# A change to a kernel

A Trainium2 kernel in raw Bass. Each change is traced through the code before it is run; then its result is given, and at the end why.

## The inputs

From the reference program:

~~~python
kernel_name = 'mk_vit_tower_d1_tok_img1024_r4_97afcf'
~~~

The reference program's inputs, by name, type and shape:

~~~text
x: float32 [16, 256, 256, 1]
L0_tok_Wa: float32 [1024, 1]
L0_tok_ba: float32 [1]
L0_tok_Wd1: float32 [3072, 3]
L0_tok_bd1: float32 [3]
L0_tok_Wd2: float32 [12288, 3]
L0_tok_bd2: float32 [3]
L0_tok_Wd3: float32 [49152, 3]
L0_tok_bd3: float32 [3]
L0_attn_W1: float32 [256, 768]
L0_attn_b1: float32 [768]
L0_attn_Wp: float32 [256, 256]
L0_attn_bp: float32 [256]
L0_ffn_Wp1: float32 [256, 128]
L0_ffn_bp1: float32 [128]
L0_ffn_Wp2: float32 [128, 8]
L0_ffn_bp2: float32 [8]
L0_ffn_W1: float32 [8, 256, 512]
L0_ffn_b1: float32 [8, 512]
L0_ffn_W2: float32 [8, 512, 256]
L0_ffn_b2: float32 [8, 256]
L0_ffn_Wo: float32 [256, 256]
L0_ffn_bo: float32 [256]
~~~

## The kernel

This version passes the check below. Parts that the changes do not touch are left out, as marked.

~~~python
from contextlib import ExitStack
import numpy as np
import concourse.bass as bass
from concourse import mybir
F32 = mybir.dt.float32
F32R = mybir.dt.float32r
BF16 = mybir.dt.bfloat16
U32 = mybir.dt.uint32
ALU = mybir.AluOpType
ACT = mybir.ActivationFunctionType
AX = mybir.AxisListType.X
P = 128
B, S, E = 16, 256, 256
H, D = 16, 16
NX, FF, NAV = 8, 512, 128
TT, CH, FT = S // P, E // P, FF // P
EPS = 1e-5
BLK = S // 8
IPT = P // BLK
TILES = B // IPT
UPI = 2
HU = H // UPI
UNITS = B * UPI
GH = 4
SLOTS = 6
KQ = SLOTS * D
KM = KQ + 2
RING = 4
BIG = -1.0e6
# ... lines 30 to 37 stand in the diff
    bounce = nc.dram_tensor("bounce", [RING, 2, 3, P, S], BF16).ap()
    with ExitStack() as ctx:
        def sb(name, shape, dt=F32):
            return ctx.enter_context(nc.sbuf_tensor(name, shape, dt))
        def sem(name):
            return ctx.enter_context(nc.semaphore(name))
        S1 = ctx.enter_context(nc.psum_tensor("S1", [P, 1536], F32))
        S2 = ctx.enter_context(nc.psum_tensor("S2", [P, 1536], F32))
        PO = ctx.enter_context(nc.psum_tensor("PO", [P, 512], F32))
        PM = ctx.enter_context(nc.psum_tensor("PM", [P, 512], F32))
        hN = sb("hN", [P, B * TT, E])
# ... lines 49 to 55 stand in the diff
        ve = sb("ve", [P, 2, TT])
        rstd = sb("rstd", [P, 2, TT])
        xn = sb("xn", [P, 2, TT, E])
        xTH = sb("xTH", [P, 2, CH, S], F32R)
        xTL = sb("xTL", [P, 2, CH, S], F32R)
        idx8 = sb("idx8", [B // 2, 2, 8], U32)
# ... lines 62 to 64 left out
        def sb(name, shape, dt=F32):
            return early.enter_context(nc.sbuf_tensor(name, shape, dt))
        QP = sb("QP", [P, RING, HU, S], BF16)
        KP = sb("KP", [P, RING, HU, S], BF16)
        arena = sb("arena", [P, ARENA])
        cur = [0]
        def carve(n):
            a = arena[:, cur[0]:cur[0] + n]
            cur[0] += n
            return a
        w1H = sb("w1H", [P, CH, 3, E], F32R)
        w1L = sb("w1L", [P, CH, 3, E], F32R)
        w1_sb = QP[:, :, :, :].rearrange("p r h t -> p (r h t)")[:, 0:2 * CH * 3 * E].bitcast(F32).rearrange(
            "p (c o e) -> p c o e", c=CH, o=3)
# ... lines 79 to 82 left out
        QF = sb("QF", [P, 2, 2, S])
        QR = sb("QR", [P, 2, 2, S])
        QB = sb("QB", [P, 2, 2, 3, S], BF16)
        Va = sb("Va", [P, 2, TT, H, D, 2])
        PT = sb("PT", [P, 2, 1536])
        OS = sb("OS", [P, 2, 2, S])
        AU = sb("AU", [P, 2, S])
        SC = sb("SC", [P, 2, S])
        AC = sb("AC", [P, RING, S])
# ... lines 92 to 119 stand in the diff
        wH = late("wH", CH * FF + FT * E)
        wL = late("wL", CH * FF + FT * E)
# ... lines 122 to 128 left out
        cur[0] = 0
        def carve(n):
            a = farena[:, cur[0]:cur[0] + n]
            cur[0] += n
            return a
# ... lines 134 to 155 left out
        gact = carve(B)
        logit = carve(NX)
# ... lines 158 to 182 stand in the diff
        s_rstd = sem("s_rstd")
        s_xn = sem("s_xn")
# ... lines 185 to 188 left out
        s_w1 = sem("s_w1")
        s_d = sem("s_d")
        s_qa = sem("s_qa")
# ... lines 192 to 254 left out
        def need(eng, s, v):
            if not isinstance(v, int) or v > 0:
                eng.wait_ge(s, v)
        def h_row(n, tt):
            return hN[:, bass.ds(n * TT + tt, 1), :].rearrange("p o e -> p (o e)")
        def bcast(ap, shape):
            return ap.to_broadcast(shape)
        FIRST, LAST = -3 * UPI, UNITS + 1
        LOOP0, LOOPS = 4, 5
# ... lines 264 to 270 stand in the diff
                    body(it * 4 + (LOOP0 + k), it * 2 + (LOOP0 + k) // 2, k, it + LOOP0 // RING)
            for u in range(ROUTE0, UNITS - 1):
# ... lines 273 to 276 left out
        def images(eng, body, count, done=0):
# ... lines 278 to 280 left out
            with eng.Fori(max(done // 2, 1), turns) as it:
                for b in range(2):
                    body(it * 2 + b, b, it)
            for n in range(turns * 2, count):
# ... lines 285 to 328 stand in the diff
            return not isinstance(n, int) or 0 <= n < B
        def y_ps(b):
# ... lines 331 to 356 stand in the diff
                    select(u, 0)
                if unit_ok(w):
                    need(pool, s_hi, w + 1)
                    need(pool, s_lo, w - 1)
                    pool.tensor_tensor(QR[:, odd, :, :], QF[:, odd, :, :], QB[:, odd, :, 0, :],
                                       ALU.subtract).then_inc(s_r1, 1)
                if unit_ok(u):
                    select(u, 1)
                if unit_ok(w):
                    need(pool, s_mid, w + 1)
                    pool.tensor_tensor(QB[:, odd, :, 2, :], QR[:, odd, :, :], QB[:, odd, :, 1, :],
                                       ALU.subtract).then_inc(s_lo, 1)
                if not odd and image_ok(n + 3):
                    b = (k // 2 + 3) % 2
                    need(pool, s_stat, (n + 4) * TT)
                    pool.sem_inc(s_turn, 1)
                    pool.tensor_scalar(ve[:, b, :], mv[:, b, :, 1], EPS, None, ALU.add).then_inc(s_dev, 1)
                    need(pool, s_dev, n + 4)
                    pool.tensor_tensor(rstd[:, b, :], ve[:, b, :], half[:, :], ALU.pow).then_inc(s_rstd, 1)
                if odd and image_ok(n + 3):
                    need(pool, s_xn, (n + 4) * TT)
                    for tt in range(TT):
                        a = h_row(n + 3, tt)
                        pool.tensor_tensor(a, a, bp_sb[:, :], ALU.add).then_inc(s_bp, 1)
            def select(u, g):
                need(pool, s_exp, u * 2 + (g + 1))
                pool.sem_inc(s_turn, 1)
                pt = PT[:, g, :]
                for v in (pt[:, 0:1024].rearrange("p (h q) -> p h q", h=GH)[:, :, 0:P],
# ... lines 386 to 432 stand in the diff
                    pool.tensor_tensor(lrstd[0:NR, :], lve[0:NR, :], half[0:NR, 0:1], ALU.pow).then_inc(f_lrs, 1)
            def split_1(n, b):
                need(pool, f_h1, n + 1)
                pool.tensor_tensor(wL[b][:, W1_], WX[b][:, W1_], wH[b][:, W1_], ALU.subtract).then_inc(f_l1, 1)
# ... lines 437 to 473 left out
        def _(sp):
            def need_sp(s, v):
# ... lines 476 to 498 stand in the diff
                    b = (k - 1) % 2
                    need_sp(s_os, u)
                    need_sp(s_ac, u - 2)
                    for c, dst in ((0, AU), (1, SC)):
                        sp.dma_start(dst[:, b, :], OS[c:P:2, b, :, :]).then_inc(s_oc[b], 16)
                if unit_ok(w):
                    r = (k + 3) % RING
                    need_sp(s_scr, (w + 1) * 16)
                    need_sp(s_p2, (w - 3) * 2)
                    for o, dst, plan in ((0, QP, ((0, 0, 3, 3), (3, 0, 2, 2), (5, 0, 1, 1))),
                                         (1, KP, ((0, 0, 1, 3), (3, 1, 1, 2), (5, 2, 1, 1)))):
                        for at, part0, parts, count in plan:
                            src = bounce[r, o, part0:part0 + parts].rearrange("s (d h) t -> (s d) (h t)", h=HU)
                            if parts < count:
# ... lines 513 to 531 stand in the diff
                        sp.dma_start(wp2_sb, wp2).then_inc(f_w, 16)
                        sp.dma_start(bp1_sb, bp1).then_inc(f_w, 16)
                        sp.dma_start(bp2_sb[0:NR, :], bcast(bp2, [NR, NX])).then_inc(f_w, 16)
                    sp.wait_ge(s_h2, (part_ + 1) * NR)
                    i0 = part_ * NR * TT
                    sp.dma_start(lastr[0:NR, :], hN[P - 1:P, i0 + 1:i0 + NR * TT:TT, :]).then_inc(f_last, 16)
# ... lines 538 to 578 left out
            for b in range(2):
                sp.wait_ge(f_out[b], 16 * (B // 2))
        @block.scalar
        def _(act):
# ... lines 583 to 607 stand in the diff
                    exponential(u, 0)
                if unit_ok(w):
                    need(act, s_d, w + 1)
                    need(act, s_lo, w - 1)
                    for o in range(2):
                        nc.scalar.activation(QF[:, odd, o, :], PM[:, o * S:(o + 1) * S], ACT.Identity,
# ... lines 614 to 633 left out
                if odd and image_ok(n + 3):
# ... lines 635 to 637 left out
                    nc.scalar.copy(xTH[:, (k // 2 + 3) % 2, :, :].rearrange("p c t -> p (c t)"),
                                   PM[:, :]).then_inc(s_xh, 1)
            def exponential(u, g):
# ... lines 641 to 649 stand in the diff
                    nc.scalar.activation(gact[:, 0:NR], PM[:, 0:NR], ACT.Gelu, bias=bp1_sb).then_inc(f_gae, 1)
            slots(act, slot, router)
            def ffn_xh(n, b):
                need(act, f_tr, n + 1)
                need(act, f_u, (n - 1) * 2)
                nc.scalar.copy(xH[b], PM[:, :]).then_inc(f_xh, 1)
# ... lines 656 to 716 left out
            ffn(3, 1, 1)
            images(act, ffn, B - 1, done=4)
# ... lines 719 to 828 stand in the diff
                dve.drain()
                for tt in range(TT):
                    dve.bn_aggr(mv[:, b, tt, :], stat[:, b, tt, :]).then_inc(done, 1)
# ... lines 832 to 837 left out
            def slot(u, n, k, lap):
# ... lines 839 to 844 left out
                if unit_ok(u + 1):
# ... lines 846 to 850 left out
                    dve.scalar_tensor_tensor(out=mB[:, b, 1, :], in0=S1[0:TT * HU, 1024:1024 + P], scalar=-1.0,
                                             in1=mB[:, b, 0, :], op0=ALU.mult, op1=ALU.subtract).then_inc(s_ms, 1)
                if unit_ok(v):
                    row_max(v, k + 2, 0)
                if unit_ok(w):
                    need(dve, s_qa, (w + 1) * 2)
# ... lines 857 to 863 stand in the diff
                if unit_ok(v):
                    row_max(v, k + 2, 1)
# ... lines 866 to 895 left out
            def row_max(v, kv, g):
# ... lines 897 to 900 left out
                dve.tensor_reduce(m[:, :, 1],
# ... lines 902 to 908 stand in the diff
                    dve.wait_ge(f_last, 16 * (part_ + 1))
                    if part_ == 0:
# ... lines 911 to 1012 left out
        def _(pe):
            mm = pe.matmul
            def three(out_, w_parts, x_parts, pick_w, pick_x, start, stop):
                (wh, wl), (xh, xl) = w_parts, x_parts
                mm(out_, pick_w(wh), pick_x(xh), start=start, stop=False)
# ... lines 1018 to 1029 stand in the diff
                    need(pe, s_qp[r], (lap + kv // RING + 1) * 96)
                need(pe, s_mx, v * 4 + 2 * g)
                for hh in range(0, GH, 2):
                    dst = S1[:, hh * S:(hh + 2) * S].rearrange("p (h q) -> p h q", h=2)[:, :, P:S]
                    mm(dst, identb[:, :], maskb[:, :].rearrange("p (o k) -> p o k", o=1).to_broadcast([P, 2, P]),
# ... lines 1035 to 1062 left out
            def weighted(u, n, k, g):
# ... lines 1064 to 1068 left out
                for kt in range(TT):
                    for j in range(GH):
# ... lines 1071 to 1073 left out
                        else:
                            dst = PO[32 * j:32 * j + 32, g * S + P:(g + 1) * S]
                            pr = PT[:, g, 1024 + j * P:1024 + (j + 1) * P]
                        ins = mm(dst, vb[:, kt, h, :, :].rearrange("p d c -> p (d c)"), pr,
                                 start=(kt == 0), stop=(kt == 1), skip_group_check=True)
                ins.then_inc(s_pv, 1)
            def pm_free(u, n, odd, step, sem_, count):
                if not isinstance(u, int):
                    return need(pe, sem_, count)
                if u >= UNITS - 1:
                    need(pe, f_xt, 1 if u < UNITS else 2)
# ... lines 1085 to 1091 stand in the diff
                need(pe, s_xt, min(n + 3, B))
            def slot(u, n, k, lap):
# ... lines 1094 to 1143 left out
                if odd and image_ok(n + 3):
                    pm_free(u, n, odd, 3, s_h2, n)
                    need(pe, s_xn, (n + 4) * TT)
                    for c in range(CH):
                        for tt in range(TT):
# ... lines 1149 to 1155 stand in the diff
                    settle(part_, step)
                    for c in range(CH):
                        ins = pe.transpose(PM[:, c * NR:(c + 1) * NR], lastr[0:NR, c * P:(c + 1) * P], ident[0:NR, 0:NR])
                    ins.then_inc(f_lt, 1)
                if step == 3:
                    settle(part_, step)
                    pe.wait_ge(f_lte, part_ + 1)
                    for c in range(CH):
                        ins = mm(PM[:, 0:NR], wp1_sb[:, c * NAV:(c + 1) * NAV], lastT[:, c * NR:(c + 1) * NR],
# ... lines 1165 to 1253 left out
    wd = np.concatenate(fine + [a["L0_tok_Wa"].reshape(BLK, -1)], axis=1)
    bd = np.concatenate([a["L0_tok_bd3"], a["L0_tok_bd2"], a["L0_tok_bd1"], a["L0_tok_ba"]]).reshape(1, 10)
# ... lines 1256 to 1266 left out
    rows = lambda m: m.reshape(-1, P, m.shape[1]).transpose(1, 0, 2).reshape(P, -1)
# ... lines 1268 to 1285 left out
~~~

## The check

Each version is built for the chip and then run in the instruction-level simulator with its race detector on. The run must end, and the outputs must be finite and agree with the reference within bounds. A version can fail by a data race, a semaphore race, a deadlock, NaN or inf, wrong values, a read of memory that it has not written, or a refusal by the build. The simulator fills memory that was never written with NaN and refuses most reads of bytes that still belong to an earlier tile. The race detector takes semaphore waits and drains, with what follows from them, as order. Queue order serves between TensorE's matmuls and transposes, except in the row-tile case below; on another engine it does not order a compute instruction's write after an earlier compute instruction's read, whatever the distance. It also counts as data races, when nothing orders them, two engines on one PSUM bank and 32-partition quadrant, reads included; two matmuls from different row tiles of one tiling mode into one bank and quadrant; and two Pool instructions in which different Q7 cores both read or both write the same 16 partitions, the cores being counted from each operand's start partition. A wait on an engine's compute instruction covers its earlier compute instructions. Most reads of SBUF or PSUM bytes last written under another tensor's name are refused, padding included.

## Change 1, to the kernel above

~~~diff
--- before.py
+++ after.py
@@ -30,8 +30,12 @@
 LVL = ((4, 128), (2, 64), (1, 32))
 LW = [3 * r * c for r, c in LVL]
 WD_OFF = [0, 3 * LW[0], 3 * (LW[0] + LW[1]), 3 * sum(LW)]
-CONSTANTS = 12 + IPT
+CONSTANTS = 21
 WD_W = 3 * sum(LW) + LVL[2][0] * LVL[2][1]
+WD_AT = [0, 3 * LW[0], 3 * (LW[0] + LW[1]), 3 * sum(LW)]
+XC_W = 2 * (128 + 64 + 32)
+NJ, CB = 10, 8
+SYNTH = (2, 2, 2, 3, 3, 4)
 ARENA = 16960
 WX_W = CH * FF + FT * E + FT + CH
 def tower(nc, x, wd, bd, w1, bqk, bv, wp, bp, wp1, bp1, wp2, bp2, wx, wo, bo, out):
@@ -49,7 +53,6 @@
         ident = sb("ident", [P, P])
         identb = sb("identb", [P, P], BF16)
         maskb = sb("maskb", [P, P], BF16)
-        blkones = sb("blkones", [P, P])
         half = sb("half", [P, 2])
         stat = sb("stat", [P, 2, TT, 6])
         mv = sb("mv", [P, 2, TT, 2])
@@ -92,28 +95,31 @@
         mx = sb("mx", [P, 2, TT * HU])
         cur[0] = 0
         flat4 = lambda m: m[:, :, :, :].rearrange("p a b c -> p (a b c)")
-        X = carve(8 * E)
-        ALO = [flat4(QF)] + [carve(2 * r * c) for r, c in LVL[1:]]
-        AHI = [flat4(QR)] + [carve(2 * r * c) for r, c in LVL[1:]]
-        SLO = [AC[:, :, :].rearrange("p a b -> p (a b)")] + [carve(2 * r * c) for r, c in LVL[1:]]
-        SHI = [flat4(OS)] + [carve(2 * r * c) for r, c in LVL[1:]]
-        DT = [carve(n) for n in LW]
-        GT = [carve(n) for n in LW]
-        AA = [carve(r * c) for r, c in LVL]
-        GA = [carve(r * c) for r, c in LVL]
-        RX = carve(8 * E)
-        WD = carve(WD_W)
-        part = carve(10)
-        z = carve(10)
-        ez = carve(10)
-        es = carve(10)
-        zmax = carve(3)
-        zsum = carve(4)
-        zrec = carve(4)
-        wg = carve(10)
-        bdt = carve(10)
-        wscale = carve(10)
+        DETAIL = [carve(9 * w).rearrange("p (j b c) -> p j b c", j=3, b=3) for r, w in LVL]
+        COARSE = carve(32)
+        COMBO = [carve(9 * w).rearrange("p (k j c) -> p k j c", k=3, j=3) for r, w in LVL]
+        ROWS = [carve(2 * TT * P).rearrange("p (h t m) -> p h t m", h=2, t=TT) for _ in LVL]
+        assert cur[0] <= B * XC_W
+        cur[0] = 0
+        XC = carve(B * XC_W).rearrange("p (n k) -> p n k", k=XC_W)
+        WPX = carve(TT * E * NJ)
+        DK = carve(4 * 8 * 3).rearrange("p (m b s) -> p m b s", m=4, b=8)
+        CF = carve(B * 4 * 3).rearrange("p (n m s) -> p n m s", n=B, m=4)
+        G8 = carve(B * 4 * 8).rearrange("p (n m b) -> p n m b", n=B, m=4)
+        GX = [carve(4 * P) for _ in range(2)]
+        MJ = carve(P // 8)
         assert cur[0] <= ARENA
+        Y1S = [OS[:, b, 0, :] for b in range(2)]
+        PROD = PT[:, 0, :].rearrange("p (n m b s) -> p n m b s", n=B, m=4, b=8)
+        qf, qr = flat4(QF), flat4(QR)
+        ONES, DIAG, RED, QS = qf[:, 0:128], qf[:, 128:256], qf[:, 256:272], qf[:, 272:432]
+        MC, PAIR, QUAD = qf[:, 432:440], qf[:, 440:444], qf[:, 444:446]
+        z, ez, wg = (qr[:, i * 160:(i + 1) * 160].rearrange("p (n j) -> p n j", n=B) for i in range(3))
+        zmax = qr[:, 480:528].rearrange("p (n l) -> p n l", n=B)
+        zsum = qr[:, 528:592].rearrange("p (n l) -> p n l", n=B)
+        zrec = qr[:, 592:656].rearrange("p (n l) -> p n l", n=B)
+        coarse = qr[:, 656:704].rearrange("p (n l) -> p n l", n=B)
+        bdt = qr[:, 704:714]
         early.close()
         def late(name, n, dt=F32R):
             return [ctx.enter_context(nc.sbuf_tensor(f"{name}{b}", [P, n], dt))[:, :] for b in range(2)]
@@ -158,25 +164,25 @@
         top8 = carve(NX)
         assert cur[0] <= FARENA
         s_cst = sem("s_cst")
+        s_zero = sem("s_zero")
+        s_rows = sem("s_rows")
+        s_combo = sem("s_combo")
         s_ones = sem("s_ones")
-        s_x = sem("s_x")
-        s_wdc = sem("s_wdc")
-        s_wd = sem("s_wd")
+        s_x = [[sem(f"s_x{tt}{g}") for g in range(4)] for tt in range(TT)]
+        s_wq = [sem(f"s_wq{l}") for l in range(3)]
+        s_bd = sem("s_bd")
         s_wts = sem("s_wts")
-        s_xfree = sem("s_xfree")
-        s_dhi = sem("s_dhi")
-        s_prod = sem("s_prod")
-        s_psum = sem("s_psum")
-        s_slo = sem("s_slo")
-        s_shi = sem("s_shi")
-        s_part = sem("s_part")
+        s_wpx = sem("s_wpx")
+        s_wpa = sem("s_wpa")
+        s_wpv = sem("s_wpv")
+        s_logit = sem("s_logit")
+        s_diag = sem("s_diag")
         s_zps = sem("s_zps")
         s_z = sem("s_z")
         s_ez = sem("s_ez")
-        s_wg = sem("s_wg")
-        s_gate = sem("s_gate")
-        s_recd = sem("s_recd")
-        s_recp = sem("s_recp")
+        s_gx = sem("s_gx")
+        s_y = sem("s_y")
+        s_y1 = sem("s_y1")
         s_h0 = sem("s_h0")
         s_stat = sem("s_stat")
         s_dev = sem("s_dev")
@@ -264,7 +270,7 @@
         ROUTE0 = LOOP0 + 4 * LOOPS
         NR = B // 2
         def slots(eng, body, router):
-            for u in range(FIRST + 3, LOOP0):
+            for u in range(0, LOOP0):
                 body(u, u // 2, u, 0)
             with eng.Fori(0, LOOPS) as it:
                 for k in range(4):
@@ -285,44 +291,32 @@
                 body(n, n % 2, n // 2)
         def nothing(t):
             pass
-        def tiles(eng, gates, synthesis, slot, split=nothing):
-            def first(i):
-                slot(FIRST + i, (FIRST + i) // 2, FIRST + i, 0)
-            gates(0)
-            synthesis(0)
-            with eng.Fori(1, TILES - 1) as t:
-                gates(t)
-                synthesis(t)
+        def prologue(eng, synth, slot):
             eng.wait_ge(s_wts, 16 * 5)
             eng.wait_ge(s_ones, 3)
-            first(0)
-            first(1)
-            split(TILES)
-            gates(TILES - 1)
-            first(2)
-            synthesis(TILES - 1)
-        def first_tile(t):
-            return isinstance(t, int) and t == 0
-        def last_tile(t):
-            return isinstance(t, int) and t == TILES - 1
-        fr, fc = LVL[0]
-        VROWS = 5
-        x3 = X.rearrange("p (r c) -> p r c", r=2 * fr)
-        rx3 = RX.rearrange("p (r c) -> p r c", r=2 * fr)
-        alo3, ahi3, slo3, shi3 = (m.rearrange("p (r c) -> p r c", r=2 * fr) for m in (ALO[0], AHI[0], SLO[0], SHI[0]))
-        d4, g4 = (m.rearrange("p (k r c) -> p k r c", k=3, r=fr) for m in (DT[0], GT[0]))
-        def rows_out(eng, need_eng, t):
-            need_eng(s_recd, t + 1)
-            need_eng(s_recp, t + 1)
-            for i in range(IPT):
-                for tt in range(TT):
-                    p0 = BLK * i + BLK // TT * tt
-                    eng.dma_start(h_row(t * IPT + i, tt),
-                                  RX[p0:p0 + BLK // TT, :].rearrange("p (r e) -> p r e", r=8)).then_inc(s_h0, 16)
-        def columns_merged(eng, r0, r1):
-            lo, hi = slo3[:, r0:r1, :], shi3[:, r0:r1, :]
-            eng.tensor_tensor(rx3[:, r0:r1, 0::2], lo, hi, ALU.add)
-            return eng.tensor_tensor(rx3[:, r0:r1, 1::2], lo, hi, ALU.subtract)
+            n = 0
+            for i, count in enumerate(SYNTH):
+                for m in range(n, n + count):
+                    synth(m)
+                n += count
+                slot(FIRST + i, (FIRST + i) // 2, FIRST + i, 0)
+        hN4 = hN[:, :, :].rearrange("p (n t) e -> p n t e", t=TT)
+        wpx = WPX.rearrange("p (t j c) -> p t j c", t=TT, j=NJ)
+        LEVELS = ((2, 0), (2, 1), (1, 0), (1, 1), (0, 0), (0, 1))
+        def wpx_bank(i):
+            return (S1, S2)[i % 6 // 3][:, i % 3 * 512:(i % 3 + 1) * 512]
+        def wpx_copy(i):
+            tt, (l, var) = i // 6, LEVELS[i % 6]
+            bank = wpx_bank(i)
+            dst = wpx[:, tt, 3 * l:(3, 6, NJ)[l], :]
+            if l == 0:
+                return dst[:, :, var::2], bank[:, 0:3 * 128].rearrange("p (j c) -> p j c", j=3)
+            e, js = (2, 3) if l == 1 else (4, 4)
+            src = bank[:, 0:js * LVL[l][1]].rearrange("p (j c o) -> p j c o", j=js, o=1)
+            return (dst.rearrange("p j (c v e) -> p j c v e", v=2, e=e)[:, :, :, var, :],
+                    src.to_broadcast([P, js, LVL[l][1], e]))
+        def y_bank(n):
+            return (S2[:, 0:512], S2[:, 512:1024])[n % 2], (S2[:, 1024:1280], PO[:, 0:E])[n % 2]
         def unit_ok(u):
             return not isinstance(u, int) or 0 <= u < UNITS
         def image_ok(n):
@@ -331,26 +325,34 @@
             return (S1 if b == 0 else S2)[:, 1024:1536]
         def g_ps(b, cols):
             return (S1 if b == 0 else S2)[:, cols]
+        def detail(l, rr):
+            r, w = LVL[l]
+            return wd[:, WD_AT[l]:WD_AT[l] + 9 * r * w].rearrange("k (b r c) -> k r b c", b=9, r=r)[:, rr, :, :]
         block = ctx.enter_context(nc.Block())
         @block.gpsimd
         def _(pool):
             pool.memset(ident[:, :], 0.0).then_inc(s_cst, 1)
             pool.memset(identb[:, :], 0.0).then_inc(s_cst, 1)
             pool.memset(maskb[:, :], 0.0).then_inc(s_cst, 1)
-            pool.memset(blkones[:, :], 0.0).then_inc(s_cst, 1)
             pool.memset(half[:, :], -0.5).then_inc(s_cst, 1)
-            for l in range(3):
-                pool.memset(wscale[:, 3 * l:3 * l + 3], 0.25 ** (l + 1)).then_inc(s_cst, 1)
-            pool.memset(wscale[:, 9:10], 0.25 ** 3).then_inc(s_cst, 1)
-            pool.wait_ge(s_cst, 9)
+            pool.wait_ge(s_zero, 3)
+            for l in (2, 1, 0):
+                r, w = LVL[l]
+                for tt in range(TT):
+                    lo = ROWS[l][:, 0, tt, :].rearrange("p (i r e) -> p i r e", i=16, r=r)
+                    for rr in range(r):
+                        v = lo[:, :, rr, :]
+                        pool.affine_select(out=v, in_=v, compare_op=ALU.not_equal, fill=1.0, base=-(BLK * rr + 16 * tt),
+                                           pattern=[[-1, 16], [0, 8 // r]], channel_multiplier=1).then_inc(s_cst, 1)
+            pool.wait_ge(s_cst, 18)
             for m in (ident, identb):
                 pool.affine_select(out=m[:, :], in_=m[:, :], compare_op=ALU.not_equal, fill=1.0, base=0,
                                    pattern=[[-1, P]], channel_multiplier=1).then_inc(s_cst, 1)
             pool.affine_select(out=maskb[:, :], in_=maskb[:, :], compare_op=ALU.is_ge, fill=BIG, base=0,
                                pattern=[[-1, P]], channel_multiplier=1).then_inc(s_cst, 1)
-            for i in range(IPT):
-                pool.wait_ge(s_cst, 12 + i)
-                pool.memset(blkones[BLK * i:BLK * i + BLK, BLK * i:BLK * i + BLK], 1.0).then_inc(s_cst, 1)
+            pool.memset(KP[KQ:P, 0:2, :, :], 1.0).then_inc(s_ones, 1)
+            pool.memset(KP[KQ:P, 2:RING, :, :], 1.0).then_inc(s_ones, 1)
+            pool.memset(Va[:, :, :, :, :, 1], 1.0).then_inc(s_ones, 1)
             def slot(u, n, k, lap):
                 w, odd = u + 4, k % 2
                 if unit_ok(u):
@@ -386,47 +388,9 @@
                           pt[:, 1024:1536].rearrange("p (h q) -> p h q", h=GH)):
                     pool.affine_select(out=v, in_=v, compare_op=ALU.is_ge, fill=0.0, base=0,
                                        pattern=[[0, GH], [1, P]], channel_multiplier=-1).then_inc(s_sel, 1)
-            def high_columns(t):
-                need(pool, s_x, (t + 1) * 16)
-                pool.tensor_tensor(ahi3, x3[:, :, 0::2], x3[:, :, 1::2], ALU.subtract).then_inc(s_xfree, 1)
-            def high_details(t):
-                if not first_tile(t):
-                    need(pool, s_gate, t * 10)
-                need(pool, s_xfree, (t + 1) * 2)
-                pool.tensor_tensor(d4[:, 1], ahi3[:, 0::2, :], ahi3[:, 1::2, :], ALU.add).then_inc(s_dhi, 1)
-                pool.tensor_tensor(d4[:, 2], ahi3[:, 0::2, :], ahi3[:, 1::2, :], ALU.subtract).then_inc(s_dhi, 1)
-            def tile_gates(t):
-                need(pool, s_part, t * 4 + 1)
-                need(pool, s_dhi, (t + 1) * 2)
-                w0 = WD_OFF[0] + 2 * LW[0]
-                pool.tensor_tensor(PT[:, 1, 0:LW[0]], DT[0], WD[:, w0:w0 + LW[0]], ALU.mult).then_inc(s_prod, 1)
-            def tile_synthesis(t):
-                if not last_tile(t):
-                    high_columns(t + 1)
-                need(pool, s_gate, t * 10 + 9)
-                pool.tensor_tensor(shi3[:, 0::2, :], g4[:, 1], g4[:, 2], ALU.add).then_inc(s_shi, 1)
-                pool.tensor_tensor(shi3[:, 1::2, :], g4[:, 1], g4[:, 2], ALU.subtract).then_inc(s_shi, 1)
-                need(pool, s_slo, t + 1)
-                need(pool, s_shi, (t + 1) * 2)
-                if not first_tile(t):
-                    need(pool, s_h0, t * (16 * IPT * TT))
-                columns_merged(pool, VROWS, 2 * fr).then_inc(s_recp, 1)
-                if not last_tile(t):
-                    high_details(t + 1)
-            pool.wait_ge(s_cst, CONSTANTS)
-            pool.memset(KP[KQ:P, 0:2, :, :], 1.0).then_inc(s_ones, 1)
-            pool.wait_ge(s_ones, 1)
-            high_columns(0)
-            high_details(0)
-            pool.wait_ge(s_dhi, 2)
-            pool.memset(KP[KQ:P, 2:RING, :, :], 1.0).then_inc(s_ones, 1)
-            pool.wait_ge(s_ones, 2)
-            pool.memset(Va[:, :, :, :, :, 1], 1.0).then_inc(s_ones, 1)
-            pool.wait_ge(s_wd, 16 * (IPT + 1))
-            def split_w1(t):
-                pool.wait_ge(s_w1, 1)
-                pool.tensor_tensor(w1L[:, :, :, :], w1_sb, w1H[:, :, :, :], ALU.subtract).then_inc(s_w1, 1)
-            tiles(pool, tile_gates, tile_synthesis, slot, split_w1)
+            pool.wait_ge(s_w1, 1)
+            pool.tensor_tensor(w1L[:, :, :, :], w1_sb, w1H[:, :, :, :], ALU.subtract).then_inc(s_w1, 1)
+            prologue(pool, nothing, slot)
             def router(part_, step):
                 if step == 1:
                     need(pool, f_lst, part_ + 1)
@@ -476,23 +440,18 @@
                 need(sp, s, v)
                 if not isinstance(v, int):
                     sp.sem_inc(sp_turn, 1)
-            sp.dma_start(X, x[0]).then_inc(s_x, 16)
-            for part_, c0, c1 in ((s_wdc, WD_OFF[1], WD_W), (s_wd, 0, WD_OFF[1])):
-                for i in range(IPT):
-                    sp.dma_start(WD[BLK * i:BLK * i + BLK, c0:c1], wd[:, c0:c1]).then_inc(part_, 16)
-            sp.dma_start(bdt, bcast(bd, [P, 10])).then_inc(s_wd, 16)
-            sp.wait_ge(s_xfree, 2)
-            sp.dma_start(X, x[1]).then_inc(s_x, 16)
+            for rr in range(LVL[0][0]):
+                sp.dma_start(DETAIL[0][BLK * rr:BLK * rr + BLK, :, :, :].rearrange("p j b c -> p (j b) c"),
+                             detail(0, rr)).then_inc(s_wq[0], 16)
+            rows = x.rearrange("a (i b) (r e) -> (a i) (b r) e", i=IPT, r=8).rearrange("n (t p) e -> t p n e", p=P)
+            for tt in range(TT):
+                for g in range(4):
+                    sp.dma_start(hN4[:, 4 * g:4 * g + 4, tt, :], rows[tt][:, 4 * g:4 * g + 4, :]).then_inc(s_x[tt][g], 16)
             sp.dma_start(w1_sb, w1).then_inc(s_wts, 16)
             sp.dma_start(wp_sb[:, :, :], wp).then_inc(s_wts, 16)
             sp.dma_start(bqk_sb[:, :, :], bqk).then_inc(s_wts, 16)
             sp.dma_start(bv_sb[:, :], bcast(bv, [P, E])).then_inc(s_wts, 16)
             sp.dma_start(bp_sb[:, :], bcast(bp, [P, E])).then_inc(s_wts, 16)
-            def tile(t):
-                if not first_tile(t) and not last_tile(t):
-                    need_sp(s_xfree, (t + 1) * 2)
-                    src = x[t + 1] if isinstance(t, int) else x[bass.ds(t + 1, 1)].rearrange("o p c -> (o p) c")
-                    sp.dma_start(X, src).then_inc(s_x, 16)
             def slot(u, n, k, lap):
                 v, w = u + 1, u + 3
                 if unit_ok(u - 1):
@@ -513,19 +472,17 @@
                                 src = bounce[r, o, part0:part0 + 1].rearrange(
                                     "s (d h) t -> s d (h t)", h=HU).to_broadcast([count, D, HU * S])
                             sp.dma_start(dst[at * D:(at + count) * D, r, :, :], src).then_inc(s_qp[r], 16)
-                if isinstance(u, int) and u == -1:
-                    rows_out(sp, need_sp, TILES - 1)
                 w = u + 4
                 if unit_ok(w):
                     need_sp(s_lo, w + 1)
                     need_sp(s_qp[k % RING], (lap + (k + 4) // RING) * 96)
                     sp.dma_start(bounce[k % RING].rearrange("o s p t -> p (o s) t"),
                                  QB[:, k % 2, :, :, :].rearrange("p o s t -> p (o s) t")).then_inc(s_scr, 16)
-            tiles(sp, tile, nothing, slot)
+            prologue(sp, nothing, slot)
             def router(part_, step):
                 if step == 0:
                     if part_ == 0:
-                        sp.wait_ge(s_h0, 16 * B * TT)
+                        sp.wait_ge(s_h0, B)
                         sp.dma_start(wo_sb, wo).then_inc(f_w, 16)
                         sp.dma_start(bo_b, bcast(bo, [P, E])).then_inc(f_w, 16)
                         sp.dma_start(wp1_sb, wp1).then_inc(f_w, 16)
@@ -583,25 +540,25 @@
             def need_act(s, v):
                 need(act, s, v)
                 act.sem_inc(act_turn, 1)
-            dt3, gt3 = ([m[l].rearrange("p (k n) -> p k n", k=3) for l in range(3)] for m in (DT, GT))
-            def tile_gates(t):
-                need(act, s_prod, t + 1)
-                nc.scalar.activation(PT[:, 1, 0:LW[0]], PT[:, 1, 0:LW[0]], ACT.Copy, scale=0.5,
-                                     accum_out=part[:, 2:3]).then_inc(s_psum, 1)
-            def tile_synthesis(t):
-                need(act, s_z, t + 1)
-                nc.scalar.activation(ez, z, ACT.Exp).then_inc(s_ez, 1)
-                need(act, s_wg, t + 1)
-                if not first_tile(t):
-                    need(act, s_recd, t)
-                    need(act, s_shi, t * 2)
-                nc.scalar.activation(GA[2], AA[2], ACT.Copy, scale=wg[:, 9:10]).then_inc(s_gate, 1)
-                for l, kinds in ((2, (0, 1, 2)), (1, (0, 1, 2)), (0, (1, 2, 0))):
-                    for c in kinds:
-                        nc.scalar.activation(gt3[l][:, c, :], dt3[l][:, c, :], ACT.Copy,
-                                             scale=wg[:, 3 * l + c:3 * l + c + 1]).then_inc(s_gate, 1)
-                if not last_tile(t):
-                    rows_out(act, need_act, t)
+            act.dma_start(DETAIL[2][0:BLK, :, :, :].rearrange("p j b c -> p (j b c)"),
+                          wd[:, WD_AT[2]:WD_AT[2] + 9 * 32]).then_inc(s_wq[2], 16)
+            act.dma_start(COARSE[0:BLK, :], wd[:, WD_AT[3]:WD_AT[3] + 32]).then_inc(s_wq[2], 16)
+            for rr in range(LVL[1][0]):
+                act.dma_start(DETAIL[1][BLK * rr:BLK * rr + BLK, :, :, :].rearrange("p j b c -> p (j b) c"),
+                              detail(1, rr)).then_inc(s_wq[1], 16)
+            act.dma_start(bdt, bcast(bd, [P, NJ])).then_inc(s_bd, 16)
+            for i in range(0, 12, 2):
+                act.wait_ge(s_wpx, i + 1)
+                dst, src = wpx_copy(i)
+                nc.scalar.activation(dst, src, ACT.Copy, scale=0.5 ** (LEVELS[i % 6][0] + 1)).then_inc(s_wpa, 1)
+            act.wait_ge(s_wts, 16 * 5)
+            nc.scalar.copy(w1H[:, :, :, :], w1_sb).then_inc(s_w1, 1)
+            act.wait_ge(s_z, 1)
+            nc.scalar.activation(ez, z, ACT.Exp).then_inc(s_ez, 1)
+            def synth(n):
+                act.wait_ge(s_y, n + 1)
+                need(act, s_h0, n - 1)
+                nc.scalar.copy(Y1S[n % 2], y_bank(n)[1]).then_inc(s_y1, 1)
             def slot(u, n, k, lap):
                 w, odd = u + 4, k % 2
                 if unit_ok(u):
@@ -641,9 +598,7 @@
                 need(act, s_p2, u * 2 + (g + 1))
                 need(act, s_pv, u * 2 + (g - 1))
                 nc.scalar.activation(PT[:, g, :], S2[:, :], ACT.Exp, scale=float(D) ** -0.5).then_inc(s_exp, 1)
-            def split_w1(t):
-                nc.scalar.copy(w1H[:, :, :, :], w1_sb).then_inc(s_w1, 1)
-            tiles(act, tile_gates, tile_synthesis, slot, split_w1)
+            prologue(act, synth, slot)
             def router(part_, step):
                 if step == 3:
                     need(act, f_ga, part_ + 1)
@@ -719,110 +674,116 @@
         @block.vector
         def _(dve):
             tt_ = dve.tensor_tensor
-            def analysis(l):
-                r, c = LVL[l]
-                s, lo, hi = (m.rearrange("p (r c) -> p r c", r=2 * r) for m in (AA[l - 1], ALO[l], AHI[l]))
-                d = DT[l].rearrange("p (k r c) -> p k r c", k=3, r=r)
-                a = AA[l].rearrange("p (r c) -> p r c", r=r)
-                tt_(lo, s[:, :, 0::2], s[:, :, 1::2], ALU.add)
-                tt_(hi, s[:, :, 0::2], s[:, :, 1::2], ALU.subtract)
+            for l in (2, 1, 0):
+                dve.memset(ROWS[l][:, 0, :, :], 0.0).then_inc(s_zero, 1)
+            dve.memset(ONES, 1.0)
+            dve.memset(DK, 0.0)
+            dve.memset(CF, 0.0)
+            for l, count in ((2, 2), (1, 2), (0, 4)):
+                k = BLK * LVL[l][0]
+                dve.wait_ge(s_wq[l], 16 * count)
+                d, m = DETAIL[l][0:k], COMBO[l][0:k]
+                tt_(m[:, 0], d[:, :, 0, :], d[:, :, 2, :], ALU.add)
+                tt_(m[:, 1], d[:, :, 0, :], d[:, :, 2, :], ALU.subtract)
+                dve.tensor_scalar(m[:, 2], d[:, :, 1, :], -1.0, None, ALU.mult)
                 dve.drain()
-                tt_(a, lo[:, 0::2, :], lo[:, 1::2, :], ALU.add)
-                tt_(d[:, 0], lo[:, 0::2, :], lo[:, 1::2, :], ALU.subtract)
-                tt_(d[:, 1], hi[:, 0::2, :], hi[:, 1::2, :], ALU.add)
-                tt_(d[:, 2], hi[:, 0::2, :], hi[:, 1::2, :], ALU.subtract)
+                dve.sem_inc(s_combo, 1)
+                if l == 2:
+                    dve.wait_ge(s_cst, CONSTANTS)
+                lo, hi = (ROWS[l][:, h, :, :].rearrange("p t (i s e) -> p (t i) s e", s=2, e=4 >> (2 - l)) for h in range(2))
+                dve.tensor_copy(hi[:, :, 0, :], lo[:, :, 0, :])
+                dve.tensor_scalar(hi[:, :, 1, :], lo[:, :, 1, :], -1.0, None, ALU.mult)
                 dve.drain()
-            def synthesis(l):
-                r, c = LVL[l]
-                s, lo, hi = (m.rearrange("p (r c) -> p r c", r=2 * r) for m in (GA[l - 1], SLO[l], SHI[l]))
-                d = GT[l].rearrange("p (k r c) -> p k r c", k=3, r=r)
-                a = GA[l].rearrange("p (r c) -> p r c", r=r)
-                tt_(lo[:, 0::2, :], a, d[:, 0], ALU.add)
-                tt_(lo[:, 1::2, :], a, d[:, 0], ALU.subtract)
-                tt_(hi[:, 0::2, :], d[:, 1], d[:, 2], ALU.add)
-                tt_(hi[:, 1::2, :], d[:, 1], d[:, 2], ALU.subtract)
+                dve.sem_inc(s_rows, 1)
+            dve.tensor_reduce(MJ, ident[:, :].rearrange("p (i b) -> p i b", b=8), AX, ALU.add)
+            dve.tensor_reduce(MC, ident[:, :].rearrange("p (i b) -> p b i", b=8), AX, ALU.add)
+            dve.drain()
+            tt_(PAIR, MC[:, 0::2], MC[:, 1::2], ALU.add)
+            dve.drain()
+            tt_(QUAD, PAIR[:, 0::2], PAIR[:, 1::2], ALU.add)
+            dve.drain()
+            means = [MC.rearrange("p (i o) -> p i o", o=1),
+                     PAIR.rearrange("p (i o) -> p i o", o=1).to_broadcast([P, 4, 2]),
+                     QUAD.rearrange("p (i o) -> p i o", o=1).to_broadcast([P, 2, 4]),
+                     ONES[:, 0:1].rearrange("p (i o) -> p i o", o=1).to_broadcast([P, 1, 8])]
+            for m, s, j in ((0, 0, 0), (0, 2, 1), (1, 0, 0), (1, 1, 1), (1, 2, 2),
+                            (2, 0, 1), (2, 1, 2), (2, 2, 3), (3, 0, 2), (3, 1, 3)):
+                dve.tensor_scalar(DK[:, m, :, s].rearrange("p (i e) -> p i e", e=2 ** j), means[j], 0.5 ** (m + j), None,
+                                  ALU.mult)
+            for i in range(1, 12, 2):
+                dve.wait_ge(s_wpx, i + 1)
+                dst, src = wpx_copy(i)
+                dve.tensor_scalar(dst, src, 0.5 ** (LEVELS[i % 6][0] + 1), None, ALU.mult).then_inc(s_wpv, 1)
+            for g in range(4):
+                for tt in range(TT):
+                    dve.wait_ge(s_x[tt][g], 16)
+                n4 = slice(4 * g, 4 * g + 4)
+                c1 = XC[:, n4, 0:256]
+                c2 = XC[:, n4, 256:384]
+                c3 = XC[:, n4, 384:448]
+                tt_(c1.rearrange("p n (t c) -> p n t c", t=TT), hN4[:, n4, :, 0::2], hN4[:, n4, :, 1::2], ALU.add)
                 dve.drain()
-                tt_(s[:, :, 0::2], lo, hi, ALU.add)
-                tt_(s[:, :, 1::2], lo, hi, ALU.subtract)
+                tt_(c2, c1[:, :, 0::2], c1[:, :, 1::2], ALU.add)
                 dve.drain()
-            def low_columns(t):
-                need(dve, s_x, (t + 1) * 16)
-                tt_(alo3, x3[:, :, 0::2], x3[:, :, 1::2], ALU.add).then_inc(s_xfree, 1)
-            def low_details(t):
+                tt_(c3, c2[:, :, 0::2], c2[:, :, 1::2], ALU.add)
+            dve.wait_ge(s_logit, 1)
+            nk = NJ * CB
+            tt_(DIAG[0:nk, :].rearrange("p (n c) -> p n c", c=CB), PO[0:nk, 0:B * CB].rearrange("p (n c) -> p n c", c=CB),
+                MC[0:nk, :].rearrange("p (o c) -> p o c", o=1).to_broadcast([nk, B, CB]), ALU.mult)
+            dve.drain()
+            dve.tensor_reduce(RED[0:nk, :], DIAG[0:nk, :].rearrange("p (n c) -> p n c", c=CB), AX, ALU.add)
+            dve.drain()
+            tt_(QS[0:nk, :].rearrange("p (n j) -> p n j", n=B),
+                RED[0:nk, :].rearrange("p (n o) -> p n o", o=1).to_broadcast([nk, B, NJ]),
+                MJ[0:nk, 0:NJ].rearrange("p (o j) -> p o j", o=1).to_broadcast([nk, B, NJ]), ALU.mult).then_inc(s_diag, 1)
+            dve.wait_ge(s_bd, 16)
+            dve.wait_ge(s_zps, 1)
+            tt_(z, PM[:, 0:B * NJ].rearrange("p (n j) -> p n j", n=B),
+                bdt.rearrange("p (o j) -> p o j", o=1).to_broadcast([P, B, NJ]), ALU.add)
+            dve.drain()
+            z4, ez4, wg4 = (m[:, :, 0:9].rearrange("p n (l c) -> p n l c", l=3) for m in (z, ez, wg))
+            spread = lambda m: m[:, :, 0:3].rearrange("p n (l o) -> p n l o", o=1).to_broadcast([P, B, 3, 3])
+            dve.tensor_reduce(zmax, z4, AX, ALU.max)
+            dve.tensor_scalar(z[:, :, 9], z[:, :, 9], -1.0, None, ALU.mult)
+            dve.drain()
+            tt_(z4, z4, spread(zmax), ALU.subtract).then_inc(s_z, 1)
+            dve.wait_ge(s_ez, 1)
+            dve.tensor_reduce(zsum[:, :, 0:3], ez4, AX, ALU.add)
+            dve.tensor_scalar(zsum[:, :, 3], ez[:, :, 9], 1.0, None, ALU.add)
+            dve.drain()
+            dve.reciprocal(zrec, zsum)
+            dve.drain()
+            tt_(wg4, ez4, spread(zrec), ALU.mult)
+            dve.tensor_copy(wg[:, :, 9], zrec[:, :, 3])
+            dve.drain()
+            tt_(CF[:, :, 1:4, 0], wg4[:, :, :, 0], wg4[:, :, :, 2], ALU.subtract)
+            tt_(CF[:, :, 0:3, 2], wg4[:, :, :, 1], wg4[:, :, :, 2], ALU.subtract)
+            dve.tensor_copy(CF[:, :, 0, 0], wg4[:, :, 0, 2])
+            tt_(coarse[:, :, 0:2], wg4[:, :, 1:3, 2], wg4[:, :, 0:2, 1], ALU.subtract)
+            tt_(coarse[:, :, 2], wg[:, :, 9], wg4[:, :, 2, 1], ALU.subtract)
+            dve.drain()
+            tt_(CF[:, :, 1:4, 1], coarse, CF[:, :, 1:4, 0], ALU.subtract)
+            dve.drain()
+            for m in range(4):
+                tt_(PROD[:, :, m, :, :], CF[:, :, m:m + 1, :].to_broadcast([P, B, 8, 3]),
+                    DK[:, m:m + 1, :, :].to_broadcast([P, B, 8, 3]), ALU.mult)
+            dve.drain()
+            dve.tensor_reduce(G8, PROD, AX, ALU.add)
+            dve.drain()
+            def expand(n):
+                need(dve, s_y, n - 1)
+                tt_(GX[n % 2].rearrange("p (m i b) -> p m i b", m=4, b=8),
+                    G8[:, n, :, :].rearrange("p m (o b) -> p m o b", o=1).to_broadcast([P, 4, 16, 8]),
+                    MJ.rearrange("p (x i o) -> p x i o", x=1, o=1).to_broadcast([P, 4, 16, 8]), ALU.mult).then_inc(s_gx, 1)
+            def synth(n):
+                if n + 1 < B:
+                    expand(n + 1)
+                dve.wait_ge(s_y, n + 1)
+                dve.wait_ge(s_y1, n + 1)
+                tt_(hN[:, n * TT:(n + 1) * TT, :].rearrange("p t (c e) -> p (t c) e", e=2),
+                    y_bank(n)[0].rearrange("p (c e) -> p c e", e=2),
+                    Y1S[n % 2].rearrange("p (c o) -> p c o", o=1).to_broadcast([P, E, 2]), ALU.add).then_inc(s_h0, 1)
                 dve.drain()
-                if not first_tile(t):
-                    need(dve, s_gate, t * 10)
-                tt_(AA[0].rearrange("p (r c) -> p r c", r=fr), alo3[:, 0::2, :], alo3[:, 1::2, :], ALU.add)
-                tt_(d4[:, 0], alo3[:, 0::2, :], alo3[:, 1::2, :], ALU.subtract)
-                dve.drain()
-                dve.sem_inc(s_part, 1)
-            scrap = {(0, 0): PT[:, 0, :], (0, 1): S1[:, :]}
-            for l, bank in ((1, S2[:, :]), (2, PO[:, :])):
-                for j in range(3):
-                    scrap[l, j] = bank[:, j * LW[l]:(j + 1) * LW[l]]
-            def tile_gates(t):
-                analysis(1)
-                analysis(2)
-                na = LVL[2][0] * LVL[2][1]
-                if first_tile(t):
-                    dve.wait_ge(s_wdc, 16 * IPT)
-                if not first_tile(t):
-                    need(dve, s_zps, t)
-                dve.tensor_tensor_reduce(PO[:, 3 * LW[2]:3 * LW[2] + na], AA[2], WD[:, WD_OFF[3]:WD_OFF[3] + na], 0.125,
-                                         0.0, ALU.mult, ALU.add, part[:, 9:10]).then_inc(s_part, 1)
-                for l, j in ((2, 0), (2, 1), (2, 2), (1, 0), (1, 1), (1, 2), (0, 0), (0, 1)):
-                    w0 = WD_OFF[l] + j * LW[l]
-                    if l == 0:
-                        if first_tile(t):
-                            dve.wait_ge(s_wd, 16 * (IPT + 1))
-                        need(dve, s_dhi, (t + 1) * 2)
-                    ins = dve.tensor_tensor_reduce(scrap[l, j], DT[l], WD[:, w0:w0 + LW[l]], 0.5 ** (l + 1), 0.0,
-                                                   ALU.mult, ALU.add, part[:, 3 * l + j:3 * l + j + 1])
-                dve.drain()
-                dve.sem_inc(s_part, 2)
-            def tile_synthesis(t):
-                need(dve, s_zps, t + 1)
-                tt_(z, PM[:, 0:10], bdt, ALU.add)
-                dve.drain()
-                z3 = z[:, 0:9].rearrange("p (l c) -> p l c", l=3)
-                dve.tensor_reduce(zmax, z3, AX, ALU.max)
-                dve.tensor_scalar(z[:, 9:10], z[:, 9:10], -1.0, None, ALU.mult)
-                dve.drain()
-                tt_(z3, z3, zmax.rearrange("p (l o) -> p l o", o=1).to_broadcast([P, 3, 3]),
-                    ALU.subtract).then_inc(s_z, 1)
-                need(dve, s_ez, t + 1)
-                dve.tensor_reduce(zsum[:, 0:3], ez[:, 0:9].rearrange("p (l c) -> p l c", l=3), AX, ALU.add)
-                dve.tensor_scalar(zsum[:, 3:4], ez[:, 9:10], 1.0, None, ALU.add)
-                tt_(es[:, 0:9], ez[:, 0:9], wscale[:, 0:9], ALU.mult)
-                dve.drain()
-                dve.reciprocal(zrec, zsum)
-                dve.drain()
-                tt_(wg[:, 0:9].rearrange("p (l c) -> p l c", l=3), es[:, 0:9].rearrange("p (l c) -> p l c", l=3),
-                    zrec[:, 0:3].rearrange("p (l o) -> p l o", o=1).to_broadcast([P, 3, 3]), ALU.mult)
-                tt_(wg[:, 9:10], zrec[:, 3:4], wscale[:, 9:10], ALU.mult)
-                dve.drain()
-                dve.sem_inc(s_wg, 1)
-                if not last_tile(t):
-                    low_columns(t + 1)
-                need(dve, s_gate, t * 10 + 4)
-                synthesis(2)
-                need(dve, s_gate, t * 10 + 7)
-                synthesis(1)
-                need(dve, s_gate, t * 10 + 10)
-                a = GA[0].rearrange("p (r c) -> p r c", r=fr)
-                tt_(slo3[:, 0::2, :], a, g4[:, 0], ALU.add)
-                tt_(slo3[:, 1::2, :], a, g4[:, 0], ALU.subtract)
-                dve.drain()
-                dve.sem_inc(s_slo, 1)
-                if not last_tile(t):
-                    low_details(t + 1)
-                need(dve, s_shi, (t + 1) * 2)
-                if not first_tile(t):
-                    need(dve, s_h0, t * (16 * IPT * TT))
-                columns_merged(dve, 0, VROWS).then_inc(s_recd, 1)
-            low_columns(0)
-            low_details(0)
-            dve.wait_ge(s_cst, CONSTANTS)
             def ln_stat(n, b, done):
                 for tt in range(TT):
                     dve.bn_stats(stat[:, b, tt, :], h_row(n, tt))
@@ -857,7 +818,6 @@
                     need(dve, s_scr, (w - 1) * 16)
                     dve.tensor_copy(QB[:, odd, :, 0, :], QF[:, odd, :, :]).then_inc(s_hi, 1)
                 if not odd and image_ok(n + 3):
-                    dve.wait_ge(s_h0, 16 * TT * IPT * ((n + 3) // IPT + 1 if isinstance(n, int) else TILES))
                     ln_stat(n + 3, b3, s_stat)
                 if odd and image_ok(n + 3):
                     ln_apply(n + 3, b3, s_rstd, s_tr, n + 2, s_xn)
@@ -902,7 +862,8 @@
                                   S1[:, 0:1024].rearrange("p (h q) -> p h q", h=GH), AX, ALU.max).then_inc(s_mx, 1)
                 dve.tensor_reduce(m[:, :, 0],
                                   S1[:, 1024:1536].rearrange("p (h q) -> p h q", h=GH), AX, ALU.max).then_inc(s_mx, 1)
-            tiles(dve, tile_gates, tile_synthesis, slot)
+            expand(0)
+            prologue(dve, synth, slot)
             def router(part_, step):
                 lr = lastr[0:NR, :]
                 if step == 1:
@@ -1018,12 +979,45 @@
                 mm(out_, pick_w(wh), pick_x(xl), start=False, stop=False)
                 return mm(out_, pick_w(wl), pick_x(xh), start=False, stop=stop)
             pe.wait_ge(s_cst, CONSTANTS)
-            def tile(t):
-                if last_tile(t):
-                    pe.wait_ge(s_qa, 2)
-                need(pe, s_part, (t + 1) * 4)
-                need(pe, s_psum, t + 1)
-                mm(PM[:, 0:10], blkones[:, :], part, start=True, stop=True).then_inc(s_zps, 1)
+            for i in range(12):
+                tt, (l, var) = i // 6, LEVELS[i % 6]
+                bank, w, k = wpx_bank(i), LVL[l][1], BLK * LVL[l][0]
+                pe.wait_ge(s_combo, 3 - l)
+                pe.wait_ge(s_rows, 3 - l)
+                if i >= 6:
+                    pe.wait_ge((s_wpa, s_wpv)[i % 2], (i - 6) // 2 + 1)
+                out_ = bank[:, 0:3 * w].rearrange("p (j c) -> p j c", j=3)
+                mm(out_, ROWS[l][0:k, 1, tt, :], COMBO[l][0:k, var], start=True, stop=False)
+                low = COMBO[l][0:k, 2] if var else DETAIL[l][0:k, :, 1, :]
+                ins = mm(out_, ROWS[l][0:k, 0, tt, :], low, start=False, stop=True)
+                if l == 2:
+                    ins = mm(bank[:, 96:128], ROWS[l][0:k, 0, tt, :], COARSE[0:k, :], start=True, stop=True)
+                ins.then_inc(s_wpx, 1)
+            nk = NJ * CB
+            for tt in range(TT):
+                pe.wait_ge(s_wpa, 3 * (tt + 1))
+                pe.wait_ge(s_wpv, 3 * (tt + 1))
+                for g in range(4):
+                    pe.wait_ge(s_x[tt][g], 16)
+                for c in range(E // CB):
+                    ins = mm(PO[0:nk, 0:B * CB], wpx[:, tt, :, c * CB:(c + 1) * CB],
+                             hN4[:, :, tt, c * CB:(c + 1) * CB], start=(tt == 0 and c == 0),
+                             stop=(tt == TT - 1 and c == E // CB - 1))
+            ins.then_inc(s_logit, 1)
+            pe.wait_ge(s_diag, 1)
+            mm(PM[:, 0:B * NJ], ONES[0:nk, :], QS[0:nk, :], start=True, stop=True).then_inc(s_zps, 1)
+            def synth(n):
+                y0, y1 = y_bank(n)
+                gx = GX[n % 2]
+                pe.wait_ge(s_gx, n + 1)
+                need(pe, s_h0, n - 1)
+                for tt in range(TT):
+                    mm(y0[:, tt * E:(tt + 1) * E], gx[:, 0:P], h_row(n, tt), start=True, stop=True)
+                mm(y1, gx[:, P:2 * P], XC[:, n, 0:256], start=True, stop=False)
+                mm(y1, gx[:, 2 * P:3 * P], XC[:, n, 256:384].rearrange("p (c o) -> p c o", o=1).to_broadcast([P, 128, 2]),
+                   start=False, stop=False)
+                mm(y1, gx[:, 3 * P:4 * P], XC[:, n, 384:448].rearrange("p (c o) -> p c o", o=1).to_broadcast([P, 64, 4]),
+                   start=False, stop=True).then_inc(s_y, 1)
             def scores_max(v, kv, lap, g):
                 r = kv % RING
                 if g == 0:
@@ -1085,7 +1079,7 @@
                 if u > ROUTE0 + 2:
                     need(pe, (f_lte, f_gae, f_lge)[min(u - ROUTE0 - 3, 2)], 1)
                 if u < 0:
-                    need(pe, s_z, TILES if u > FIRST + 2 else TILES - 1)
+                    need(pe, s_z, 1)
                 need(pe, s_qa, 2 * min(u + 4 + (step > 0), UNITS))
                 need(pe, s_va, min(n + 1 + (odd or step > 2), B))
                 need(pe, s_h2, min(n - 1 + (odd and step > 2), B))
@@ -1149,7 +1143,7 @@
                             ins = pe.transpose(PM[:, c * S + tt * P:c * S + (tt + 1) * P],
                                                xn[:, (k // 2 + 3) % 2, tt, c * P:(c + 1) * P], ident[:, :])
                     ins.then_inc(s_tr, 1)
-            tiles(pe, nothing, tile, slot)
+            prologue(pe, synth, slot)
             def router(part_, step):
                 if step == 2:
                     pe.wait_ge(f_ln, part_ + 1)
~~~

### Trace

1. The diff, in order.
   - Constants: `CONSTANTS = 21`, plus `XC_W` and `SYNTH`. `blkones` is gone.
   - Arena: recarved into DETAIL, COARSE, COMBO and ROWS, overlaid by XC, then WPX, DK, CF, G8, GX and MJ. Small work goes to QF, QR, PT and OS.
   - Semaphores: new `s_zero`, `s_rows`, `s_combo`, `s_wpx`, `s_wpa`, `s_wpv`, `s_gx`, `s_y`, `s_y1`. `s_h0` is now counted by VectorE.
   - Drivers: `tiles` becomes `prologue`.
   - Pool: ROWS masks by `affine_select`, then two KP memsets and the Va memset with no waits among them. The tile work is removed.
   - SP and ACT: new loads, `wpx` copies, `synth`.
   - DVE: combos, means, gates, `expand`, `synth`.
   - PE: 12 `wpx` groups, logits in PO, sums in PM, and `synth` in S2 and PO.

2. Does `s_cst` reach its constant? Pool memsets ident, identb, maskb and half: 4. The ROWS loop gives 2·(1+2+4) = 14, so 18, which is what `pool.wait_ge(s_cst, 18)` needs. Three more selects give 21. `s_zero` reaches 3 from the first three DVE memsets, before any DVE wait, so the count is right and no cycle forms.

3. Does the arena hold? DETAIL 9·224 = 2016, COARSE 32, COMBO 2016, ROWS 3·512 = 1536: 5600 ≤ 7168. The second carve is 7168 + 5120 + 96 + 192 + 512 + 1024 + 16 = 14128 ≤ 16960. QR slices end at 714 of 1024. PROD takes 16·4·8·3 = 1536, the whole of `PT[:, 0, :]`. All of it fits.

4. Can XC overwrite ROWS or COMBO while PE still reads them? DVE writes `c1` only after its loop `for i in range(1, 12, 2)`, whose last wait is `s_wpx` ≥ 12. That covers all 12 PE groups. WPX starts at 7168, outside the overlay. Closed.

5. PSUM in the `wpx` phase. Group i=0 uses S1 bank 0 (ACT copies it), i=1 uses S1 bank 1 (DVE), and i=6 returns to S1 bank 0 after `s_wpa` ≥ 1. i=7 waits `s_wpv` ≥ 1, and i=11 waits `s_wpv` ≥ 3. For l=2 the COARSE matmul has `start=True` in the same bank, which clears bits but not data, and nothing accumulates there afterwards. Closed.

6. PSUM in `synth`. n=0 uses S2 bank 0 and S2 bank 2; n=1 uses S2 bank 1 and PO. n=2 waits `s_h0` ≥ 1, and DVE increments that only after `s_y1` ≥ 1, so both readers have finished. n=15 waits 14. PE's first use of S2 follows `s_gx`, which comes after DVE's gate chain and so after `s_wpv`; the ACT copies are covered by `s_wpa` ≥ 6 in the logit loop. PO is read by DVE for DIAG before the `s_gx` increments. Y1S has `need(act, s_h0, n - 1)`. GX has `need(dve, s_y, n - 1)`. All close.

7. Pool's plain memsets. Earlier, `pool.wait_ge(s_cst, CONSTANTS)` stood before the first KP memset, `s_ones` ≥ 1 stood after it, and `s_ones` ≥ 2 stood between the second one and Va. The new order is:
   `pool.affine_select(out=maskb[:, :], ...)`
   `pool.memset(KP[KQ:P, 0:2, :, :], 1.0)`
   `pool.memset(KP[KQ:P, 2:RING, :, :], 1.0)`
   `pool.memset(Va[:, :, :, :, :, 1], 1.0)`.
   Is any of these a pair of different Q7 cores on the same partitions? KQ = 6·16 = 96, so a KP memset starts at partition 96 and covers 32 partitions. Counted from the operand's start, cores 0 and 1 write partitions 96–111 and 112–127. The maskb select covers 0–127 from partition 0, so cores 6 and 7 write those same two groups. The Va memset likewise has cores 6 and 7 there. The two KP memsets agree with each other, both on cores 0 and 1.

8. Does anything order those pairs? The last Pool wait before them is `s_cst` ≥ 18, which covers the ROWS masks and the first memsets but not the ident, identb and maskb selects (increments 19 to 21). No wait or drain stands between maskb and KP, or between KP and Va. The GPSIMD reference in the Trainium skill says consecutive Pool instructions are not a barrier between the cores: each core starts its share of the next one while others may still be writing. The check counts two writes by different cores to the same 16 partitions as a data race without asking for the same bytes, so different tensor names do not help. `pool.wait_ge(s_w1, 1)` comes after all of them and on another semaphore. The suspicion stands, at maskb against KP first and at KP against Va next.

9. Could something else come first? Deadlock: the ACT w1 copy waits on `s_wts`, loaded by SP with no wait before it, and Pool waits on `s_w1` only after its `s_ones` increments. `s_ones` reaches 3. Engines and memory: Pool touches only SBUF. VectorE takes one PSUM input per instruction (`y_bank` from PSUM, Y1S from SBUF; PO with MC; PM with bdt). Matmul outputs stay within 512 columns. No build fault appears in the printed lines.

10. Values. Each ROWS mask marks k = 32·rr + 16·tt + i, matching the DETAIL partition blocks of 32. SYNTH sums to 16, so all images are rebuilt before slot -1, and image 0 is ready before slot -6 normalises it. `s_h0` ends at 16 = B, as the router's wait expects. Nothing wrong shows.

11. Weighing. The Pool pairs of steps 7 and 8 sit at the head of the program, on every schedule, with their separating waits removed. Every other new access examined closes. The forecast is a data race reported between the maskb `affine_select` and the first `KP[KQ:P, ...]` memset, or between KP and Va.

Verdict before the run: it fails with a data race (chance of passing: 6 in 100).

### Result

The version was refused by the build.

~~~text
AssertionError: matmul: the stationary operand (lhsT) lowers to [[16960, 128], [256, 10], [1, 8]], which must be a [K, M] pattern with exactly one free dimension (got 3 dims including the partition dim); slice or rearrange lhsT so its free dims merge (the compiler back end: "RHS AP can only have one free dimension")
  line 1277, in kernel: tower(nc, **args)
  line 973, in tower: @block.tensor
  line 1003, in _: ins = mm(PO[0:nk, 0:B * CB], wpx[:, tt, :, c * CB:(c + 1) * CB],
~~~

## Trying a fix

The message refuses the stationary operand of the logit matmul. `wpx` is carved as `(t j c)`, so `wpx[:, tt, :, c * CB:(c + 1) * CB]` has 10 gates at step 256 and 8 columns at step 1. These cannot merge; 16960 is the arena's row. The change's layout set this off. The repair needs 80 adjacent elements. Order `(t c j)` gives them and leaves `wpx_copy` with its three free dims, whereas column-chunk blocks would need four at level 1. Product row becomes column·10 + gate, so `MC` and `MJ`, built for groups of 8, need counterparts for groups of 10. The other printed stationary operands have one free dim. The refusal also hid the Pool overlap of steps 7 and 8, so its two waits return.

~~~diff
--- before.py
+++ after.py
@@ -115,4 +115,5 @@
         ONES, DIAG, RED, QS = qf[:, 0:128], qf[:, 128:256], qf[:, 256:272], qf[:, 272:432]
         MC, PAIR, QUAD = qf[:, 432:440], qf[:, 440:444], qf[:, 444:446]
+        LC, LJ = qf[:, 446:454], qf[:, 454:464]
         z, ez, wg = (qr[:, i * 160:(i + 1) * 160].rearrange("p (n j) -> p n j", n=B) for i in range(3))
         zmax = qr[:, 480:528].rearrange("p (n l) -> p n l", n=B)
@@ -302,5 +303,5 @@
                 slot(FIRST + i, (FIRST + i) // 2, FIRST + i, 0)
         hN4 = hN[:, :, :].rearrange("p (n t) e -> p n t e", t=TT)
-        wpx = WPX.rearrange("p (t j c) -> p t j c", t=TT, j=NJ)
+        wpx = WPX.rearrange("p (t c j) -> p t j c", t=TT, j=NJ)
         LEVELS = ((2, 0), (2, 1), (1, 0), (1, 1), (0, 0), (0, 1))
         def wpx_bank(i):
@@ -351,6 +352,8 @@
             pool.affine_select(out=maskb[:, :], in_=maskb[:, :], compare_op=ALU.is_ge, fill=BIG, base=0,
                                pattern=[[-1, P]], channel_multiplier=1).then_inc(s_cst, 1)
+            pool.wait_ge(s_cst, CONSTANTS)
             pool.memset(KP[KQ:P, 0:2, :, :], 1.0).then_inc(s_ones, 1)
             pool.memset(KP[KQ:P, 2:RING, :, :], 1.0).then_inc(s_ones, 1)
+            pool.wait_ge(s_ones, 2)
             pool.memset(Va[:, :, :, :, :, 1], 1.0).then_inc(s_ones, 1)
             def slot(u, n, k, lap):
@@ -698,4 +701,6 @@
             dve.tensor_reduce(MJ, ident[:, :].rearrange("p (i b) -> p i b", b=8), AX, ALU.add)
             dve.tensor_reduce(MC, ident[:, :].rearrange("p (i b) -> p b i", b=8), AX, ALU.add)
+            dve.tensor_reduce(LC, ident[:, 0:NJ * CB].rearrange("p (c j) -> p c j", j=NJ), AX, ALU.add)
+            dve.tensor_reduce(LJ, ident[:, 0:NJ * CB].rearrange("p (c j) -> p j c", j=NJ), AX, ALU.add)
             dve.drain()
             tt_(PAIR, MC[:, 0::2], MC[:, 1::2], ALU.add)
@@ -730,5 +735,5 @@
             nk = NJ * CB
             tt_(DIAG[0:nk, :].rearrange("p (n c) -> p n c", c=CB), PO[0:nk, 0:B * CB].rearrange("p (n c) -> p n c", c=CB),
-                MC[0:nk, :].rearrange("p (o c) -> p o c", o=1).to_broadcast([nk, B, CB]), ALU.mult)
+                LC[0:nk, :].rearrange("p (o c) -> p o c", o=1).to_broadcast([nk, B, CB]), ALU.mult)
             dve.drain()
             dve.tensor_reduce(RED[0:nk, :], DIAG[0:nk, :].rearrange("p (n c) -> p n c", c=CB), AX, ALU.add)
@@ -736,5 +741,5 @@
             tt_(QS[0:nk, :].rearrange("p (n j) -> p n j", n=B),
                 RED[0:nk, :].rearrange("p (n o) -> p n o", o=1).to_broadcast([nk, B, NJ]),
-                MJ[0:nk, 0:NJ].rearrange("p (o j) -> p o j", o=1).to_broadcast([nk, B, NJ]), ALU.mult).then_inc(s_diag, 1)
+                LJ[0:nk, :].rearrange("p (o j) -> p o j", o=1).to_broadcast([nk, B, NJ]), ALU.mult).then_inc(s_diag, 1)
             dve.wait_ge(s_bd, 16)
             dve.wait_ge(s_zps, 1)
@@ -1001,5 +1006,5 @@
                     pe.wait_ge(s_x[tt][g], 16)
                 for c in range(E // CB):
-                    ins = mm(PO[0:nk, 0:B * CB], wpx[:, tt, :, c * CB:(c + 1) * CB],
+                    ins = mm(PO[0:nk, 0:B * CB], WPX[:, (tt * E + c * CB) * NJ:(tt * E + (c + 1) * CB) * NJ],
                              hN4[:, :, tt, c * CB:(c + 1) * CB], start=(tt == 0 and c == 0),
                              stop=(tt == TT - 1 and c == E // CB - 1))
~~~

Each logit matmul now loads 80 adjacent elements, and `LC` and `LJ` pick the diagonal and gate for rows column·10 + gate. They fill QF columns 446 to 464 of 1024 and precede an existing drain. The two Pool waits count only earlier Pool increments, 21 and 2, so no cycle forms. The remaining risk is a fault that the refusal hid, in a later matmul, the values or the order of the new phases. A pass is more likely than not. Chance of passing: 66 in 100.

The patched version passed the check.

The pass confirms that the build accepts 80 adjacent elements as the stationary operand and that the new masks give values within bounds; the patched version was not run on a chip. The layout cures the refusal. The message asks for one free dim and not for adjacent elements, so the 80 adjacent elements are one way to meet it and not a need. The two Pool waits came in the same patch and no run tested them alone, so no run shows the race they are meant to close. They give up the overlap of maskb with KP and of KP with Va. Two more VectorE reductions are added.

## Why change 1 failed

The rule, one free dim for the stationary operand, comes from the message. Two free dims of more than one element each merge only where the outer step equals the inner step times the inner count, so a slice of the inner dim can break a merge that the whole dim would allow, as it does here. Before the change nine of the ten partial logits came from VectorE and one from a Pool product that ScalarE summed, and a matmul with `blkones[:, :]`, a plain two-dim operand, added them across partitions. The Pool waits have no part in this message.

On a chip. The build refuses this version, so no program exists and nothing reaches a chip.

The trace in hindsight. The forecast named the wrong failure. Step 9 closed the build question with "No build fault appears in the printed lines". It checked engines, PSUM inputs and output width, but did not form the access pattern of `wpx[:, tt, :, c * CB:(c + 1) * CB]`, whose steps follow from the carve `"p (t j c) -> p t j c"` and were visible before the run.

Steps 7 and 8 named another suspicion, the Pool pairs maskb against KP and KP against Va. The build stopped first, so that race was not run. The printed code supports it under the check's rule, and the patched version no longer has those pairs unordered: it adds `pool.wait_ge(s_cst, CONSTANTS)` and `pool.wait_ge(s_ones, 2)`. Step 11 forecast that race because step 9 had missed the build fault, and a build refusal precedes any race.

To carry over. When a change adds a matmul or alters the layout of its lhsT, write out the step and count pairs of the lhsT and confirm that the free dims merge into one, before tracing races that need a built program.
